# A change to a kernel

A Trainium2 kernel in raw Bass. Each change is traced through the code before it is run; then its result is given, and at the end why.

## The inputs

From the reference program:

~~~python
kernel_name = 'mk_adaln_ffn_d2_seqx_r4_25aa64'
~~~

The reference program's inputs, by name, type and shape:

~~~text
x: float32 [32, 64, 1024]
itok_B_0_15: int32 [32]
L0_cond_weight: float32 [16, 1024, 1024]
L0_ffn_W_base: float32 [1024, 1024]
L0_ffn_b_base: float32 [1024]
L0_ffn_W_router: float32 [8, 1024]
L0_ffn_lora_A: float32 [8, 16, 1024]
L0_ffn_lora_B: float32 [8, 1024, 16]
L1_cond_weights: float32 [16, 64, 64]
L1_ffn_up: float32 [16, 64, 256]
L1_ffn_down: float32 [16, 256, 64]
L1_ffn_perm: int32 [1024]
~~~

## The kernel

This version passes the check below.

~~~python
from contextlib import ExitStack
import concourse.bass as bass
from concourse import mybir
F32 = mybir.dt.float32
F32R = mybir.dt.float32r
I32 = mybir.dt.int32
ALU = mybir.AluOpType
ACT = mybir.ActivationFunctionType
AX_X = mybir.AxisListType.X
P = 128
SEQS, TOK, D = 32, 64, 1024
IDS = 16
EXPERTS, RANK = 8, 16
HEADS, HD, HIDDEN = 16, 64, 256
ER = EXPERTS * RANK
AR = ER + EXPERTS
KT = D // P
PAIRS = SEQS // 2
GSEQ = 8
GP = GSEQ // 2
GROUPS = SEQS // GSEQ
GT = GSEQ * TOK
STEPS = KT
LAST = GROUPS * STEPS
XBUF = 4
HALF = D // 2
BIG = -3.0e38
SEQ_BITS = 5
CS = KT // 2
def build(nc, xT, x_seq, ids, adapters, w_base, b_base, lora_a_router, lora_b, mix, up, down, perm, out):
    ctx = ExitStack()
    with ctx:
        def sem(name):
            return ctx.enter_context(nc.semaphore(name))
        start = (nc.sbuf_base + P - 1) // P * P
        used = [0]
        def region(kib):
            used[0] += int(kib * 1024)
            return start + used[0] - int(kib * 1024)
        def at(offset, name, shape, dt=F32):
            return nc.alloc_sbuf_tensor_at(name, shape, dt, offset=offset)
        weights_at = region(64)
        ring = at(weights_at, "ring", [P, KT, 2, D])
        base_t = at(weights_at, "base_t", [P, KT, 2, KT, P], F32R)
        c_at = region(64)
        c_all = at(c_at, "c_all", [P, KT, SEQS * TOK])
        c_lo = at(c_at, "c_lo", [P, KT, SEQS * TOK], F32R)
        split_at = region(32)
        base_rows = at(split_at, "base_rows", [P, KT, KT, P])
        c_hi = at(split_at, "c_hi", [P, KT, GT], F32R)
        b_hi = at(split_at + 4 * 4096, "b_hi", [P, KT, P], F32R)
        hw_hi = at(split_at + 5 * 4096, "hw_hi", [P, GT], F32R)
        x_in_at = region(8)
        x_in = at(x_in_at, "x_in", [P, 2, 2, KT, TOK])
        up_raw = at(x_in_at, "up_raw", [P, 2, HIDDEN])
        up_hi = at(x_in_at + 2048, "up_hi", [P, 2, HIDDEN], F32R)
        up_lo = at(x_in_at + 4096, "up_lo", [P, 2, HIDDEN], F32R)
        down_sb = at(x_in_at + 6144, "down_sb", [P, 2, 2, 2, HD])
        c_tok_at = region(8)
        c_tok = at(c_tok_at, "c_tok", [P, D])
        my_id = at(c_tok_at, "my_id", [SEQS, 1], I32)
        all_ids = at(c_tok_at + 128, "all_ids", [SEQS, SEQS], I32)
        my_number = at(c_tok_at + 256, "my_number", [SEQS, 1])
        number = at(c_tok_at + 384, "number", [SEQS, SEQS])
        my_key = at(c_tok_at + 512, "my_key", [SEQS, 1])
        all_keys = at(c_tok_at + 640, "all_keys", [SEQS, SEQS])
        smaller = at(c_tok_at + 768, "smaller", [SEQS, SEQS])
        rank = at(c_tok_at + 896, "rank", [SEQS, 1])
        placed = at(c_tok_at + 1024, "placed", [SEQS, SEQS])
        ones = at(c_tok_at + 1152, "ones", [SEQS, P])
        c_pair = at(c_tok_at + 4096, "c_pair", [P, KT, P])
        act_sb = at(c_tok_at, "act_sb", [P, 4, GT])
        ar_at = region(4.25)
        ar_sb = at(ar_at, "ar_sb", [P, KT, AR])
        y_split = at(ar_at, "y_split", [P, 2, GT], F32R)
        hw_at, b_at = region(8), region(4)
        hw_t = at(hw_at, "hw_t", [P, SEQS * TOK])
        hw_lo = at(hw_at, "hw_lo", [P, SEQS * TOK], F32R)
        b_rows = at(b_at, "b_rows", [P, KT, ER])
        b_lo = at(b_at, "b_lo", [P, KT, P], F32R)
        xres = at(region(8), "xres", [P, XBUF, GT])
        x1_tok = at(region(2), "x1_tok", [P, GT])
        mix_at = region(4)
        mix_sb = at(mix_at, "mix_sb", [P, 2, GP, P])
        h_l = at(mix_at + 2048, "h_l", [P, AR])
        hw = at(mix_at + 2048 + 544, "hw", [P, ER])
        small = [at(mix_at + 2048 + 544 + 512 + 32 * i, f"small{i}", [P, EXPERTS]) for i in range(7)]
        ident = at(region(0.5), "ident", [P, P])
        bias = at(region(0.03125), "bias", [P, KT])
        perm_sb = at(region(0.03125), "perm_sb", [P, KT], I32)
        row_in = at(region(0.03125), "row_in", [P, KT], I32)
        row_out = at(region(0.03125), "row_out", [P, KT], I32)
        ids_sb = at(region(0.125), "ids_sb", [1, SEQS], I32)
        order = at(region(0.5), "order", [1, 4, SEQS], I32)
        ahead = at(region(0.03125), "ahead", [P, EXPERTS])
        score, first, second, rest, mixw = small[:5]
        m1, m2, gap, th, best1, best2, w1, w2 = (
            (small[5] if i < 4 else small[6])[:, 2 * (i % 4):2 * (i % 4) + 1] for i in range(8))
        assert used[0] <= nc.sbuf_usable_end - start
        banks = [ctx.enter_context(nc.psum_tensor(f"bank{i}", [P, GT], F32)) for i in range(8)]
        acc = [banks[0:2], banks[2:4]]
        turn_ps, router_ps, hw_ps = banks[4:6], banks[6], banks[7]
        base_ps = [banks[4:6], banks[2:4]]
        b_ps = banks[0:2]
        sorted_ps = banks[7]
        u_ps, c_ps, tr_ps, y_ps, d_ps = banks[0:4], banks[4], banks[5], banks[6], banks[7]
        ids_in, sort_ids_in, perm_in, ar_in, b_in, bias_in, mix_in, up_in = (
            sem(n) for n in ("ids_in", "sort_ids_in", "perm_in", "ar_in", "b_in", "bias_in", "mix_in", "up_in"))
        base_in = [sem(f"base_in{j}") for j in range(KT)]
        x_in_in = [sem(f"x_in_in{i}") for i in range(2)]
        slot_in = [[sem(f"slot_in{z}_{k}") for k in range(KT)] for z in range(2)]
        xres_in = [sem(f"xres_in{i}") for i in range(XBUF)]
        stored = [sem(f"stored{i}") for i in range(XBUF)]
        down_in = [sem(f"down_in{i}") for i in range(2)]
        waited = sem("waited")
        mix_cleared = sem("mix_cleared")
        ident_ok, consts, number_ok, sorting, placed_ok, sorted_done, order_ok = (
            sem(n) for n in ("ident_ok", "consts", "number_ok", "sorting", "placed_ok", "sorted_done", "order_ok"))
        rows_ok, row_in_step, row_out_step = (sem(n) for n in ("rows_ok", "row_in_step", "row_out_step"))
        b_tr, b_hi_ok, b_ok, base_tr, base_turned, base_hi_ok, base_ok = (
            sem(n) for n in ("b_tr", "b_hi_ok", "b_ok", "base_tr", "base_turned", "base_hi_ok", "base_ok"))
        block_done, c_tok_ok, turn_done, c_pair_ok, c_kept, last_kept = (
            sem(n) for n in ("block_done", "c_tok_ok", "turn_done", "c_pair_ok", "c_kept", "last_kept"))
        router_done, gap_ok, tanh_ok, chain, hw_ok, hw_tr_done, hw_t_ok = (
            sem(n) for n in ("router_done", "gap_ok", "tanh_ok", "chain", "hw_ok", "hw_tr_done", "hw_t_ok"))
        part_used, c_hi_ok, c_lo_ok, hw_hi_ok, hw_lo_ok, up_hi_ok, up_ok = (
            sem(n) for n in ("part_used", "c_hi_ok", "c_lo_ok", "hw_hi_ok", "hw_lo_ok", "up_hi_ok", "up_ok"))
        c_done, x1_ok, tr_done, x1_tok_ok, y_done, y_hi_ok, y_ok = (
            sem(n) for n in ("c_done", "x1_ok", "tr_done", "x1_tok_ok", "y_done", "y_hi_ok", "y_ok"))
        u_done, act_ok, d_done, fin_ok = (sem(n) for n in ("u_done", "act_ok", "d_done", "fin_ok"))
        x_rows = xT.rearrange("d (g t) -> (d g) t", t=GT)
        out_rows = out.rearrange("d (g t) -> (d g) t", t=GT)
        bias_rows = b_base.rearrange("(d a) -> d a", a=1)
        def over_steps(eng, step):
            step(0, 0)
            step(0, 1)
            with eng.Fori(0, GROUPS - 1) as g:
                for j in range(2, STEPS + 2):
                    step(g + j // STEPS, j % STEPS)
            for j in range(2, STEPS):
                step(GROUPS - 1, j)
        def last_seqs(eng):
            return [eng.value_load(order[0:1, 2, (z + 1) * PAIRS - 1:(z + 1) * PAIRS], min_val=0, max_val=SEQS - 1)
                    for z in range(2)]
        def c_bank(g, j):
            return u_ps[3] if early(g, j, 2) and j == 1 else c_ps
        def early(g, j, n):
            return isinstance(g, int) and g * STEPS + j < n
        block = ctx.enter_context(nc.Block())
        @block.sync
        def _(sp):
            sp.dma_start(perm_sb[:, :], perm).then_inc(perm_in, 16)
            sp.dma_start(my_id[:, :], ids.rearrange("(s a) -> s a", a=1)).then_inc(sort_ids_in, 16)
            sp.dma_start(ids_sb[:, :], ids.rearrange("(a s) -> a s", a=1)).then_inc(ids_in, 16)
            sp.wait_ge(order_ok, 1)
            def of_order(row, t, z, most):
                return sp.value_load(order[0:1, row, bass.ds(t + z * PAIRS, 1)], min_val=0, max_val=most)
            def load_pair(t, half):
                for z in range(2):
                    seq = of_order(2, t, z, SEQS - 1)
                    sp.dma_start(x_in[:, half, z, :, :],
                                 x_seq[bass.ds(seq, 1), :, :, :].rearrange("a p k t -> p (a k) t")) \
                        .then_inc(x_in_in[half], 16)
                which = [of_order(1, t, z, IDS - 1) for z in range(2)]
                changed = None if isinstance(t, int) and t == 0 else [of_order(3, t, z, 1) for z in range(2)]
                def rows(z, k):
                    sp.dma_start(ring[:, k, z, :], adapters[bass.ds(which[z], 1), k * P:(k + 1) * P, :]
                                 .rearrange("a p o -> p (a o)")).then_inc(slot_in[z][k], 16)
                for k in range(KT):
                    for z in range(2):
                        if changed is None:
                            rows(z, k)
                            continue
                        with sp.If(changed[z]):
                            sp.wait_ge(block_done, (t - 1) * KT + k + 1)
                            rows(z, k)
                        with sp.Else():
                            sp.wait_ge(slot_in[z][k], t * 16)
                            sp.sem_inc(slot_in[z][k], 16)
            load_pair(0, 0)
            load_pair(1, 1)
            with sp.Fori(1, PAIRS // 2) as i:
                for half in range(2):
                    sp.wait_ge(block_done, (i * 2 + half - 1) * KT)
                    load_pair(i * 2 + half, half)
            def load_up(j):
                for z in range(2):
                    sp.dma_start(up_raw[z * HD:(z + 1) * HD, :, :],
                                 up[:, 2 * j * HIDDEN:(2 * j + 2) * HIDDEN].rearrange("d (h m) -> d h m", h=2)) \
                        .then_inc(up_in, 16)
            def load_down(j):
                sp.dma_start(down_sb[:, j % 2, :, :, :], down[:, 2 * j:2 * j + 2, :, :]).then_inc(down_in[j % 2], 16)
            def load_mix(g, p):
                which = [sp.value_load(ids_sb[0:1, bass.ds(g * GSEQ + 2 * p + z, 1)], min_val=0, max_val=IDS - 1)
                         for z in range(2)]
                for z in range(2):
                    sp.dma_start(mix_sb[z * TOK:(z + 1) * TOK, bass.ds(g % 2, 1), p, z * TOK:(z + 1) * TOK],
                                 mix[bass.ds(which[z], 1), :, :].rearrange("a c d -> c a d")).then_inc(mix_in, 16)
            sp.wait_ge(ids_in, 16)
            sp.wait_ge(consts, 2)
            for p in range(GP):
                load_mix(0, p)
            sp.wait_ge(block_done, PAIRS * KT)
            load_up(0)
            load_down(0)
            load_down(1)
            sp.wait_ge(mix_cleared, 1)
            def steps(g, more):
                for j in range(STEPS):
                    if more or j + 1 < STEPS:
                        sp.wait_ge(up_ok, g * STEPS + j + 1)
                        load_up((j + 1) % STEPS)
                    if more and 2 <= j < 2 + GP:
                        if j == 2:
                            sp.wait_ge(y_done, g * STEPS + 1)
                        load_mix(g + 1, j - 2)
                    if more or j + 2 < STEPS:
                        sp.wait_ge(d_done, g * STEPS + j + 1)
                        load_down((j + 2) % STEPS)
            with sp.Fori(0, GROUPS - 1) as g:
                steps(g, True)
            steps(GROUPS - 1, False)
        @block.gpsimd
        def _(pool):
            def on_its_own():
                pool.sem_inc(waited, 1)
            def gather(dst, table, rows, signal):
                pool.indirect_dma_start(dst, None, table, bass.IndirectOffsetOnAxis(ap=rows, axis=0)) \
                    .then_inc(signal, 16)
            def next_row(rows, stepped, j, n):
                pool.tensor_scalar(rows[:, j:j + 1], rows[:, j:j + 1], 1, None, ALU.add).then_inc(stepped, 1)
                pool.wait_ge(stepped, n + 1)
                on_its_own()
            pool.iota(number[:, :], pattern=[[1, SEQS]], base=0, channel_multiplier=0,
                      allow_small_or_imprecise_dtypes=True).then_inc(number_ok, 1)
            pool.iota(my_number[:, :], pattern=[[0, 1]], base=0, channel_multiplier=1,
                      allow_small_or_imprecise_dtypes=True).then_inc(number_ok, 1)
            pool.memset(ones[:, :], 1.0).then_inc(number_ok, 1)
            pool.memset(ident[:, :], 0.0).then_inc(ident_ok, 1)
            pool.wait_ge(ident_ok, 1)
            pool.affine_select(out=ident[:, :], in_=ident[:, :], compare_op=ALU.not_equal, fill=1.0, base=0,
                               pattern=[[-1, P]], channel_multiplier=1).then_inc(ident_ok, 1)
            pool.iota(ahead[:, :], pattern=[[-1, EXPERTS]], base=EXPERTS, channel_multiplier=0,
                      allow_small_or_imprecise_dtypes=True).then_inc(consts, 1)
            pool.memset(mix_sb[:, 0, :, :], 0.0).then_inc(consts, 1)
            pool.sem_inc(c_kept, 2)
            pool.wait_ge(perm_in, 16)
            for j in range(KT):
                gather(base_rows[:, j, :, :].rearrange("p k o -> p (k o)"), w_base, perm_sb[:, j:j + 1], base_in[j])
            def keep_pair(t):
                seqs = [pool.value_load(order[0:1, 2, bass.ds(t + z * PAIRS, 1)], min_val=0, max_val=SEQS - 1)
                        for z in range(2)]
                pool.wait_ge(c_pair_ok, t * 2 + 2)
                on_its_own()
                for z in range(2):
                    pool.tensor_copy(c_all[:, :, bass.ds(seqs[z] * TOK, TOK)], c_pair[:, :, z * TOK:(z + 1) * TOK]) \
                        .then_inc(c_kept, 1)
            pool.wait_ge(order_ok, 1)
            keep_pair(0)
            for j in range(KT):
                gather(b_rows[:, j, :], lora_b, perm_sb[:, j:j + 1], b_in)
            for j in range(KT):
                gather(bias[:, j:j + 1], bias_rows, perm_sb[:, j:j + 1], bias_in)
            pool.wait_ge(rows_ok, 2)
            for s in range(XBUF):
                next_row(row_in, row_in_step, s, s)
                gather(xres[:, s, :], x_rows, row_in[:, s:s + 1], xres_in[s])
            with pool.Fori(1, PAIRS - 1) as t:
                keep_pair(t)
            pool.wait_ge(hw_t_ok, PAIRS * 2)
            pool.memset(mix_sb[:, 1, :, :], 0.0).then_inc(mix_cleared, 1)
            def store(g, j):
                next_row(row_out, row_out_step, j, g * STEPS + j)
                pool.wait_ge(fin_ok, g * STEPS + j + 1)
                on_its_own()
                pool.indirect_dma_start(out_rows, bass.IndirectOffsetOnAxis(ap=row_out[:, j:j + 1], axis=0),
                                        xres[:, j % XBUF, :], None).then_inc(stored[j % XBUF], 16)
            def refill(g, j):
                b, nj = j % XBUF, (j + XBUF) % STEPS
                next_row(row_in, row_in_step, nj, g * STEPS + j + XBUF)
                pool.wait_ge(stored[b], (g * (STEPS // XBUF) + j // XBUF + 1) * 16)
                on_its_own()
                gather(xres[:, b, :], x_rows, row_in[:, nj:nj + 1], xres_in[b])
            with pool.Fori(0, GROUPS - 1) as g:
                for j in range(STEPS):
                    store(g, j)
                    refill(g, j)
            for j in range(STEPS):
                store(GROUPS - 1, j)
                if j < STEPS - XBUF:
                    refill(GROUPS - 1, j)
            for b in range(XBUF):
                pool.wait_ge(stored[b], GROUPS * (STEPS // XBUF) * 16)
        @block.tensor
        def _(pe):
            def transposes(dst, srcs, signal):
                for i, src in enumerate(srcs):
                    last = pe.transpose(dst[i // 4][:, (i % 4) * P:(i % 4 + 1) * P], src, ident[:, :])
                last.then_inc(signal, 1)
            def adapter_blocks(i, half, ks):
                t = i * 2 + half
                for k in ks:
                    if k == 0:
                        pe.wait_ge(x_in_in[half], i * 32 + 32)
                    for z in range(2):
                        pe.wait_ge(slot_in[z][k], t * 16 + 16)
                    for h in range(2):
                        for z in range(2):
                            last = pe.matmul(acc[half][h][z * TOK:(z + 1) * TOK, :], x_in[:, half, z, k, :],
                                             ring[:, k, z, h * HALF:(h + 1) * HALF],
                                             start=(k == 0), stop=(k == KT - 1), skip_group_check=True)
                    last.then_inc(block_done, 1)
            def turn(t):
                pe.wait_ge(c_tok_ok, t * 2 + 2)
                transposes(turn_ps, [c_tok[:, k * P:(k + 1) * P] for k in range(KT)], turn_done)
            def router(t):
                pe.wait_ge(c_pair_ok, t * 2 + 2)
                for k in range(KT):
                    last = pe.matmul(router_ps[:, 0:AR], c_pair[:, k, :], ar_sb[:, k, :],
                                     start=(k == 0), stop=(k == KT - 1))
                last.then_inc(router_done, 1)
            def turn_hw(t):
                pe.wait_ge(hw_ok, t + 1)
                pe.transpose(hw_ps[:, 0:P], hw[:, :], ident[:, :]).then_inc(hw_tr_done, 1)
            def turn_base(j):
                pe.wait_ge(base_in[j], 16)
                if j >= 2:
                    pe.wait_ge(base_turned, j - 1)
                transposes(base_ps[j % 2], [base_rows[:, j, k, :] for k in range(KT)], base_tr)
            def pair(i, half):
                t = i * 2 + half
                adapter_blocks(i, half, range(0, 2))
                turn(t - 1)
                adapter_blocks(i, half, range(2, 4))
                router(t - 1)
                adapter_blocks(i, half, range(4, 8))
                turn_hw(t - 1)
            pe.wait_ge(placed_ok, 1)
            pe.matmul(sorted_ps[:, 0:SEQS], ones[:, :], placed[:, :], start=True, stop=True).then_inc(sorted_done, 1)
            pe.wait_ge(ident_ok, 2)
            for j in range(KT // 2):
                turn_base(j)
            for k in range(KT // 2):
                adapter_blocks(0, 0, [k])
                turn_base(KT // 2 + k)
            adapter_blocks(0, 0, range(KT // 2, KT))
            pe.wait_ge(base_turned, KT)
            pe.wait_ge(ar_in, 16)
            with pe.Fori(0, PAIRS // 2 - 1) as i:
                pair(i, 1)
                pair(i + 1, 0)
            adapter_blocks(PAIRS // 2 - 1, 1, range(0, 2))
            turn(PAIRS - 2)
            pe.wait_ge(b_in, KT * 16)
            transposes(b_ps, [b_rows[:, j, :] for j in range(KT)], b_tr)
            adapter_blocks(PAIRS // 2 - 1, 1, range(2, 4))
            router(PAIRS - 2)
            adapter_blocks(PAIRS // 2 - 1, 1, range(4, 8))
            turn_hw(PAIRS - 2)
            turn(PAIRS - 1)
            router(PAIRS - 1)
            def base(g, j, part):
                if part == 0 and not early(g, j, 2):
                    pe.wait_ge(x1_ok, g * STEPS + j)
                ks = range(part * KT // CS, (part + 1) * KT // CS)
                if j == 0:
                    pe.wait_ge(c_hi_ok, g * CS + part + 1)
                for k in ks:
                    for w in range(2):
                        pe.matmul(c_bank(g, j)[:, :], base_t[:, j, w, k, :],
                                  c_hi[:, k, :], start=(k == 0 and w == 0), stop=False)
                if j == 0:
                    pe.wait_ge(c_lo_ok, g * CS + part + 1)
                for k in ks:
                    last = pe.matmul(c_bank(g, j)[:, :], base_t[:, j, 0, k, :], c_lo[:, k, bass.ds(g * GT, GT)],
                                     start=False, stop=False)
                if j == STEPS - 1:
                    last.then_inc(part_used, 1)
            def lora(g, j):
                if j == 0:
                    pe.wait_ge(hw_lo_ok, g + 1)
                pe.matmul(c_bank(g, j)[:, :], b_hi[:, j, :], hw_hi[:, :], start=False, stop=False)
                pe.matmul(c_bank(g, j)[:, :], b_lo[:, j, :], hw_hi[:, :], start=False, stop=False)
                pe.matmul(c_bank(g, j)[:, :], b_hi[:, j, :], hw_lo[:, bass.ds(g * GT, GT)],
                          start=False, stop=True).then_inc(c_done, 1)
            def to_tokens(j):
                transposes([tr_ps], [xres[:, j % XBUF, p * P:(p + 1) * P] for p in range(GP)], tr_done)
            def mix_tokens(g, j):
                pe.wait_ge(x1_tok_ok, g * STEPS + j + 1)
                if j == 0:
                    pe.wait_ge(mix_in, (g + 1) * (GSEQ * 16))
                for p in range(GP):
                    last = pe.matmul(y_ps[:, p * P:(p + 1) * P], x1_tok[:, p * P:(p + 1) * P],
                                     mix_sb[:, bass.ds(g % 2, 1), p, :].rearrange("c a d -> c (a d)"),
                                     start=True, stop=True)
                last.then_inc(y_done, 1)
            def up_heads(g, j):
                pe.wait_ge(up_ok, g * STEPS + j + 1)
                for head in range(2):
                    pe.wait_ge(y_ok, (g * STEPS + j) * 2 + head + 1)
                    for m in range(2):
                        for w in (up_hi, up_lo):
                            last = pe.matmul(u_ps[2 * head + m][:, :], w[:, head, m * P:(m + 1) * P],
                                             y_split[:, head, :], start=(w is up_hi), stop=(w is up_lo))
                        last.then_inc(u_done, 1)
            def down_heads(g, j):
                pe.wait_ge(act_ok, (g * STEPS + j) * 4 + 4)
                pe.wait_ge(down_in[j % 2], (g * (STEPS // 2) + j // 2 + 1) * 16)
                for m in range(2):
                    for head in range(2):
                        last = pe.matmul(d_ps[head * HD:(head + 1) * HD, :], down_sb[:, j % 2, head, m, :],
                                         act_sb[:, 2 * head + m, :], start=(m == 0), stop=(m == 1),
                                         skip_group_check=True)
                last.then_inc(d_done, 1)
            def first_step():
                for part in range(CS):
                    base(0, 0, part)
                base(0, 1, 0)
                base(0, 1, 1)
                turn_hw(PAIRS - 1)
                base(0, 1, 2)
                pe.wait_ge(b_ok, 1)
                lora(0, 0)
            def second_step():
                pe.wait_ge(x1_ok, 1)
                to_tokens(0)
                base(0, 1, 3)
                lora(0, 1)
                mix_tokens(0, 0)
                pe.wait_ge(x1_ok, 2)
                up_heads(0, 0)
                pe.wait_ge(base_ok, KT)
            def step(g, j):
                if early(g, j, 1):
                    first_step()
                    return
                if early(g, j, 2):
                    second_step()
                    return
                g1, j1 = (g, j - 1) if j >= 1 else (g - 1, STEPS - 1)
                g2, j2 = (g, j - 2) if j >= 2 else (g - 1, STEPS + j - 2)
                base(g, j, 0)
                to_tokens(j1)
                base(g, j, 1)
                down_heads(g2, j2)
                mix_tokens(g1, j1)
                base(g, j, 2)
                base(g, j, 3)
                lora(g, j)
                up_heads(g1, j1)
            pe.wait_ge(base_ok, 6)
            over_steps(pe, step)
            pe.wait_ge(x1_ok, LAST)
            to_tokens(STEPS - 1)
            mix_tokens(GROUPS - 1, STEPS - 1)
            down_heads(GROUPS - 1, STEPS - 2)
            up_heads(GROUPS - 1, STEPS - 1)
            pe.wait_ge(fin_ok, LAST - 1)
            down_heads(GROUPS - 1, STEPS - 1)
        @block.scalar
        def _(act):
            act.dma_start(all_ids[:, :], ids.rearrange("(a s) -> a s", a=1).broadcast_to([SEQS, SEQS])) \
                .then_inc(sort_ids_in, 16)
            act.dma_start(ar_sb[:, :, :], lora_a_router.rearrange("(k p) e -> p k e", p=P)).then_inc(ar_in, 16)
            def out_of_acc(t, half):
                act.wait_ge(block_done, (t + 1) * KT)
                nc.scalar.copy(c_tok[:, 0:HALF], acc[half][0][:, :]).then_inc(c_tok_ok, 1)
            def turned(t):
                act.wait_ge(turn_done, t + 1)
                act.wait_ge(c_kept, t * 2 + 2)
                nc.scalar.copy(c_pair[:, 0:KT // 2, :], turn_ps[0][:, :].rearrange("p (k t) -> p k t", t=P)) \
                    .then_inc(c_pair_ok, 1)
            def keep_last(half, seqs):
                for z in range(2):
                    nc.scalar.copy(c_all[:, half * KT // 2:(half + 1) * KT // 2, bass.ds(seqs[z] * TOK, TOK)],
                                   turn_ps[half][:, :].rearrange("p (k z t) -> p k z t", z=2, t=TOK)[:, :, z, :]) \
                        .then_inc(last_kept, 1)
            def tanh(t):
                act.wait_ge(gap_ok, t + 1)
                nc.scalar.activation(th, gap, ACT.Tanh, scale=0.5).then_inc(tanh_ok, 1)
            def base_leading(j):
                act.wait_ge(block_done, (PAIRS - 1) * KT + j + 1)
                nc.scalar.copy(base_t[:, j, 0, :, :], base_rows[:, j, :, :]).then_inc(base_hi_ok, 1)
            def pair(t, half):
                out_of_acc(t, half)
                turned(t)
                tanh(t)
            for j in range(KT):
                act.wait_ge(base_tr, j + 1)
                for h in range(2):
                    last = nc.scalar.copy(base_rows[:, j, h * KT // 2:(h + 1) * KT // 2, :],
                                          base_ps[j % 2][h][:, :].rearrange("p (k o) -> p k o", o=P))
                last.then_inc(base_turned, 1)
            pair(0, 0)
            with act.Fori(0, PAIRS // 2 - 2) as i:
                pair(i * 2 + 1, 1)
                pair(i * 2 + 2, 0)
            pair(PAIRS - 3, 1)
            out_of_acc(PAIRS - 2, 0)
            turned(PAIRS - 2)
            for j in range(0, 4):
                base_leading(j)
            tanh(PAIRS - 2)
            for j in range(4, 6):
                base_leading(j)
            act.wait_ge(b_tr, 1)
            act.wait_ge(base_ok, 5)
            for h in range(2):
                last = nc.scalar.copy(b_hi[:, h * KT // 2:(h + 1) * KT // 2, :],
                                      b_ps[h][:, :].rearrange("p (j o) -> p j o", o=P))
            last.then_inc(b_hi_ok, 1)
            seqs = last_seqs(act)
            out_of_acc(PAIRS - 1, 1)
            turned(PAIRS - 1)
            keep_last(0, seqs)
            def c_leading(g, part):
                ks = slice(part * KT // CS, (part + 1) * KT // CS)
                if not (isinstance(g, int) and g == 0):
                    act.wait_ge(part_used, (g - 1) * CS + part + 1)
                nc.scalar.copy(c_hi[:, ks, :], c_all[:, ks, bass.ds(g * GT, GT)]).then_inc(c_hi_ok, 1)
            def hw_leading(g):
                nc.scalar.copy(hw_hi[:, :], hw_t[:, bass.ds(g * GT, GT)]).then_inc(hw_hi_ok, 1)
            def gelu(g, j, i):
                act.wait_ge(u_done, (g * STEPS + j) * 4 + i + 1)
                nc.scalar.activation(act_sb[:, i, :], u_ps[i][:, :], ACT.Gelu).then_inc(act_ok, 1)
            def x1_tokens(g, j):
                act.wait_ge(tr_done, g * STEPS + j + 1)
                nc.scalar.copy(x1_tok[:, :], tr_ps[:, :]).then_inc(x1_tok_ok, 1)
            def up_leading(g, j):
                act.wait_ge(up_in, (g * STEPS + j) * 32 + 32)
                nc.scalar.copy(up_hi[:, :, :], up_raw[:, :, :]).then_inc(up_hi_ok, 1)
            def y_leading(g, j):
                act.wait_ge(y_done, g * STEPS + j + 1)
                for head in range(2):
                    nc.scalar.copy(y_split[0:HD, head, :], y_ps[head * HD:(head + 1) * HD, :]).then_inc(y_hi_ok, 1)
            def step(g, j):
                g1, j1 = (g, j - 1) if j >= 1 else (g - 1, STEPS - 1)
                g2, j2 = (g, j - 2) if j >= 2 else (g - 1, STEPS + j - 2)
                if early(g, j, 1):
                    act.wait_ge(base_ok, 6)
                    act.wait_ge(c_kept, PAIRS * 2)
                    act.wait_ge(last_kept, 4)
                    for part in range(CS):
                        c_leading(g, part)
                    tanh(PAIRS - 1)
                    act.wait_ge(hw_t_ok, PAIRS * 2)
                    hw_leading(g)
                    base_leading(6)
                    base_leading(7)
                elif j == 0:
                    act.wait_ge(c_done, g * STEPS)
                    hw_leading(g)
                splits = j == STEPS - 1 and not (isinstance(g, int) and g == GROUPS - 1)
                if not early(g, j, 2):
                    for i in range(4):
                        gelu(g2, j2, i)
                if splits:
                    c_leading(g + 1, 0)
                if not early(g, j, 1):
                    x1_tokens(g1, j1)
                if splits:
                    c_leading(g + 1, 1)
                if not early(g, j, 1):
                    up_leading(g1, j1)
                    y_leading(g1, j1)
                if splits:
                    c_leading(g + 1, 2)
                    c_leading(g + 1, 3)
            over_steps(act, step)
            for i in range(3):
                gelu(GROUPS - 1, STEPS - 2, i)
            x1_tokens(GROUPS - 1, STEPS - 1)
            gelu(GROUPS - 1, STEPS - 2, 3)
            up_leading(GROUPS - 1, STEPS - 1)
            y_leading(GROUPS - 1, STEPS - 1)
            for i in range(4):
                gelu(GROUPS - 1, STEPS - 1, i)
        @block.vector
        def _(dve):
            LINKS = 13
            n_sort = [0]
            def sorted_by(ins):
                n_sort[0] += 1
                ins.then_inc(sorting, 1)
                dve.wait_ge(sorting, n_sort[0])
            shift = float(1 << SEQ_BITS)
            dve.wait_ge(sort_ids_in, 32)
            dve.wait_ge(number_ok, 3)
            nc.vector.scalar_tensor_tensor(out=my_key[:, :], in0=my_id[:, :], scalar=shift, in1=my_number[:, :],
                                           op0=ALU.mult, op1=ALU.add)
            sorted_by(nc.vector.scalar_tensor_tensor(out=all_keys[:, :], in0=all_ids[:, :], scalar=shift,
                                                     in1=number[:, :], op0=ALU.mult, op1=ALU.add))
            sorted_by(nc.vector.tensor_scalar(smaller[:, :], all_keys[:, :], my_key[:, 0:1], None, ALU.is_lt))
            sorted_by(nc.vector.reduce_sum(rank[:, :], smaller[:, :], AX_X))
            nc.vector.tensor_scalar(placed[:, :], number[:, :], rank[:, 0:1], my_key[:, 0:1], ALU.is_equal, ALU.mult) \
                .then_inc(placed_ok, 1)
            dve.wait_ge(sorted_done, 1)
            sorted_by(nc.vector.tensor_copy(order[:, 0, :], sorted_ps[0:1, 0:SEQS]))
            nc.vector.tensor_scalar(order[:, 2, :], order[:, 0, :], SEQS - 1, None, ALU.bitwise_and)
            sorted_by(nc.vector.tensor_scalar(order[:, 1, :], order[:, 0, :], SEQ_BITS, None, ALU.logical_shift_right))
            sorted_by(nc.vector.tensor_tensor(order[:, 3, 1:SEQS], order[:, 1, 1:SEQS], order[:, 1, 0:SEQS - 1],
                                              ALU.not_equal))
            nc.vector.memset(order[:, 3, 0:1], 1)
            nc.vector.memset(order[:, 3, PAIRS:PAIRS + 1], 1).then_inc(order_ok, 1)
            dve.wait_ge(perm_in, 16)
            for rows in (row_in, row_out):
                nc.vector.tensor_scalar(rows[:, :], perm_sb[:, :], GROUPS, -1, ALU.mult, ALU.add).then_inc(rows_ok, 1)
            dve.wait_ge(consts, 2)
            def out_of_acc(t, half):
                dve.wait_ge(block_done, (t + 1) * KT)
                nc.vector.tensor_copy(c_tok[:, HALF:D], acc[half][1][:, :]).then_inc(c_tok_ok, 1)
            def turned(t):
                dve.wait_ge(turn_done, t + 1)
                dve.wait_ge(c_kept, t * 2 + 2)
                nc.vector.tensor_copy(c_pair[:, KT // 2:KT, :],
                                      turn_ps[1][:, :].rearrange("p (k t) -> p k t", t=P)) \
                    .then_inc(c_pair_ok, 1)
            def route(t):
                n = [0]
                def link(ins):
                    n[0] += 1
                    ins.then_inc(chain, 1)
                    dve.wait_ge(chain, t * LINKS + n[0])
                logits = h_l[:, ER:AR]
                dve.wait_ge(router_done, t + 1)
                link(nc.vector.tensor_copy(h_l[:, :], router_ps[:, 0:AR]))
                link(nc.vector.reduce_max(m1, logits, AX_X))
                link(nc.vector.scalar_tensor_tensor(out=score[:, :], in0=logits, scalar=m1,
                                                    in1=ahead[:, :], op0=ALU.is_equal, op1=ALU.mult))
                link(nc.vector.reduce_max(best1, score[:, :], AX_X))
                link(nc.vector.tensor_scalar(first[:, :], score[:, :], best1, None, ALU.is_equal))
                link(nc.vector.scalar_tensor_tensor(out=rest[:, :], in0=first[:, :], scalar=BIG,
                                                    in1=logits, op0=ALU.mult, op1=ALU.add))
                link(nc.vector.reduce_max(m2, rest[:, :], AX_X))
                nc.vector.tensor_tensor(gap, m1, m2, ALU.subtract).then_inc(gap_ok, 1)
                link(nc.vector.scalar_tensor_tensor(out=score[:, :], in0=rest[:, :], scalar=m2,
                                                    in1=ahead[:, :], op0=ALU.is_equal, op1=ALU.mult))
                link(nc.vector.reduce_max(best2, score[:, :], AX_X))
                link(nc.vector.tensor_scalar(second[:, :], score[:, :], best2, None, ALU.is_equal))
                dve.wait_ge(tanh_ok, t + 1)
                nc.vector.tensor_scalar(w1, th, 1.0, None, ALU.add)
                link(nc.vector.tensor_scalar(w2, th, -1.0, 1.0, ALU.mult, ALU.add))
                link(nc.vector.tensor_scalar(mixw[:, :], first[:, :], w1, None, ALU.mult))
                link(nc.vector.scalar_tensor_tensor(out=mixw[:, :], in0=second[:, :], scalar=w2,
                                                    in1=mixw[:, :], op0=ALU.mult, op1=ALU.add))
                nc.vector.tensor_tensor(hw[:, :].rearrange("p (e r) -> p e r", r=RANK),
                                        h_l[:, 0:ER].rearrange("p (e r) -> p e r", r=RANK),
                                        mixw[:, :].rearrange("p (e a) -> p e a", a=1).broadcast_to([P, EXPERTS, RANK]),
                                        ALU.mult).then_inc(hw_ok, 1)
                assert n[0] == LINKS
            def hw_turned(t):
                seqs = [dve.value_load(order[0:1, 2, bass.ds(t + z * PAIRS, 1)], min_val=0, max_val=SEQS - 1)
                        for z in range(2)]
                dve.wait_ge(hw_tr_done, t + 1)
                for z in range(2):
                    nc.vector.tensor_copy(hw_t[:, bass.ds(seqs[z] * TOK, TOK)], hw_ps[:, z * TOK:(z + 1) * TOK]) \
                        .then_inc(hw_t_ok, 1)
            def keep_last(half, seqs):
                for z in range(2):
                    nc.vector.tensor_copy(c_all[:, half * KT // 2:(half + 1) * KT // 2, bass.ds(seqs[z] * TOK, TOK)],
                                          turn_ps[half][:, :].rearrange("p (k z t) -> p k z t", z=2, t=TOK)[:, :, z, :]) \
                        .then_inc(last_kept, 1)
            def base_rest(j):
                dve.wait_ge(base_hi_ok, j + 1)
                nc.vector.tensor_tensor(base_t[:, j, 1, :, :], base_rows[:, j, :, :],
                                        base_t[:, j, 0, :, :].bitcast(F32), ALU.subtract).then_inc(base_ok, 1)
            def pair(t, half):
                out_of_acc(t, half)
                turned(t)
                route(t)
                hw_turned(t)
            out_of_acc(0, 0)
            turned(0)
            route(0)
            hw_turned(0)
            with dve.Fori(0, PAIRS // 2 - 2) as i:
                pair(i * 2 + 1, 1)
                pair(i * 2 + 2, 0)
            pair(PAIRS - 3, 1)
            out_of_acc(PAIRS - 2, 0)
            turned(PAIRS - 2)
            for j in range(0, 4):
                base_rest(j)
            route(PAIRS - 2)
            for j in range(4, 6):
                base_rest(j)
            seqs = last_seqs(dve)
            out_of_acc(PAIRS - 1, 1)
            turned(PAIRS - 1)
            keep_last(1, seqs)
            hw_turned(PAIRS - 2)
            dve.wait_ge(b_hi_ok, 1)
            for h in range(2):
                ks = slice(h * KT // 2, (h + 1) * KT // 2)
                last = nc.vector.tensor_tensor(b_lo[:, ks, :], b_ps[h][:, :].rearrange("p (j o) -> p j o", o=P),
                                               b_hi[:, ks, :].bitcast(F32), ALU.subtract)
            last.then_inc(b_ok, 1)
            dve.wait_ge(bias_in, KT * 16)
            def c_rest(g, part):
                ks = slice(part * KT // CS, (part + 1) * KT // CS)
                dve.wait_ge(c_hi_ok, g * CS + part + 1)
                nc.vector.tensor_tensor(c_lo[:, ks, bass.ds(g * GT, GT)], c_all[:, ks, bass.ds(g * GT, GT)],
                                        c_hi[:, ks, :].bitcast(F32), ALU.subtract).then_inc(c_lo_ok, 1)
            def hw_rest(g):
                dve.wait_ge(hw_hi_ok, g + 1)
                nc.vector.tensor_tensor(hw_lo[:, bass.ds(g * GT, GT)], hw_t[:, bass.ds(g * GT, GT)],
                                        hw_hi[:, :].bitcast(F32), ALU.subtract).then_inc(hw_lo_ok, 1)
            def layer0_out(g, j):
                b = j % XBUF
                dve.wait_ge(c_done, g * STEPS + j + 1)
                dve.wait_ge(xres_in[b], (g * (STEPS // XBUF) + j // XBUF + 1) * 16)
                nc.vector.scalar_tensor_tensor(out=xres[:, b, :], in0=c_bank(g, j)[:, :], scalar=bias[:, j:j + 1],
                                               in1=xres[:, b, :], op0=ALU.add, op1=ALU.add).then_inc(x1_ok, 1)
            def up_rest(g, j):
                dve.wait_ge(up_hi_ok, g * STEPS + j + 1)
                nc.vector.tensor_tensor(up_lo[:, :, :], up_raw[:, :, :], up_hi[:, :, :].bitcast(F32),
                                        ALU.subtract).then_inc(up_ok, 1)
            def y_rest(g, j):
                for head in range(2):
                    dve.wait_ge(y_hi_ok, (g * STEPS + j) * 2 + head + 1)
                    nc.vector.tensor_tensor(y_split[HD:P, head, :], y_ps[head * HD:(head + 1) * HD, :],
                                            y_split[0:HD, head, :].bitcast(F32), ALU.subtract).then_inc(y_ok, 1)
            def result(g, j):
                b = j % XBUF
                dve.wait_ge(d_done, g * STEPS + j + 1)
                nc.vector.tensor_tensor(xres[:, b, :], d_ps[:, :], xres[:, b, :], ALU.add).then_inc(fin_ok, 1)
            def step(g, j):
                g1, j1 = (g, j - 1) if j >= 1 else (g - 1, STEPS - 1)
                g2, j2 = (g, j - 2) if j >= 2 else (g - 1, STEPS + j - 2)
                if early(g, j, 1):
                    for part in range(CS):
                        c_rest(g, part)
                    route(PAIRS - 1)
                    hw_turned(PAIRS - 1)
                if j == 0:
                    hw_rest(g)
                splits = j == STEPS - 1 and not (isinstance(g, int) and g == GROUPS - 1)
                if splits:
                    c_rest(g + 1, 0)
                    c_rest(g + 1, 1)
                if not early(g, j, 2):
                    result(g2, j2)
                if not early(g, j, 1):
                    up_rest(g1, j1)
                    y_rest(g1, j1)
                if splits:
                    c_rest(g + 1, 2)
                layer0_out(g, j)
                if splits:
                    c_rest(g + 1, 3)
                if early(g, j, 2) and j == 1:
                    base_rest(6)
                    base_rest(7)
            over_steps(dve, step)
            up_rest(GROUPS - 1, STEPS - 1)
            y_rest(GROUPS - 1, STEPS - 1)
            result(GROUPS - 1, STEPS - 2)
            result(GROUPS - 1, STEPS - 1)
def kernel(x, itok_B_0_15, L0_cond_weight, L0_ffn_W_base, L0_ffn_b_base, L0_ffn_W_router, L0_ffn_lora_A,
           L0_ffn_lora_B, L1_cond_weights, L1_ffn_up, L1_ffn_down, L1_ffn_perm):
    import numpy as np
    import concourse.bacc as bacc
    from concourse.bass_utils import run_bass_kernel_spmd
    x, L0_cond_weight, lora_a, lora_b, router, up, down = (
        np.asarray(a) for a in (x, L0_cond_weight, L0_ffn_lora_A, L0_ffn_lora_B, L0_ffn_W_router, L1_ffn_up, L1_ffn_down))
    arrays = {
        "xT": x.reshape(SEQS * TOK, D).T,
        "x_seq": x.reshape(SEQS, TOK, KT, P).transpose(0, 3, 2, 1),
        "ids": np.asarray(itok_B_0_15),
        "adapters": L0_cond_weight.transpose(0, 2, 1),
        "w_base": np.asarray(L0_ffn_W_base),
        "b_base": np.asarray(L0_ffn_b_base),
        "lora_a_router": np.concatenate([lora_a.reshape(ER, D), router], axis=0).T,
        "lora_b": lora_b.transpose(1, 0, 2).reshape(D, ER),
        "mix": np.asarray(L1_cond_weights),
        "up": up.transpose(1, 0, 2).reshape(HD, HEADS * HIDDEN),
        "down": down.reshape(HEADS, 2, P, HD).transpose(2, 0, 1, 3),
        "perm": np.asarray(L1_ffn_perm).reshape(KT, P).T,
    }
    arrays = {k: np.ascontiguousarray(a) for k, a in arrays.items()}
    nc = bacc.Bacc("TRN2", target_bir_lowering=False, num_devices=1)
    args = [nc.dram_tensor(f"{k}_dram", a.shape, mybir.dt.from_np(a.dtype), kind="ExternalInput").ap()
            for k, a in arrays.items()]
    out = nc.dram_tensor("out_dram", (D, SEQS * TOK), F32, kind="ExternalOutput").ap()
    build(nc, *args, out)
    result = run_bass_kernel_spmd(nc, [{f"{k}_dram": a for k, a in arrays.items()}], core_ids=[0])
    return result.results[0]["out_dram"].T.reshape(SEQS, TOK, D)
~~~

## The check

Each version is built for the chip and then run in the instruction-level simulator with its race detector on. The run must end, and the outputs must be finite and agree with the reference within bounds. A version can fail by a data race, a semaphore race, a deadlock, NaN or inf, wrong values, a read of memory that it has not written, or a refusal by the build. The simulator fills memory that was never written with NaN and refuses most reads of bytes that still belong to an earlier tile.

## Change 1, to the kernel above

~~~diff
--- before.py
+++ after.py
@@ -68,6 +68,7 @@
         rank = at(c_tok_at + 896, "rank", [SEQS, 1])
         placed = at(c_tok_at + 1024, "placed", [SEQS, SEQS])
         ones = at(c_tok_at + 1152, "ones", [SEQS, P])
+        counts = at(c_tok_at + 2048, "counts", [1, 2, 2, PAIRS])
         c_pair = at(c_tok_at + 4096, "c_pair", [P, KT, P])
         act_sb = at(c_tok_at, "act_sb", [P, 4, GT])
         ar_at = region(4.25)
@@ -91,7 +92,7 @@
         row_in = at(region(0.03125), "row_in", [P, KT], I32)
         row_out = at(region(0.03125), "row_out", [P, KT], I32)
         ids_sb = at(region(0.125), "ids_sb", [1, SEQS], I32)
-        order = at(region(0.5), "order", [1, 4, SEQS], I32)
+        order = at(region(0.625), "order", [1, 5, SEQS], I32)
         ahead = at(region(0.03125), "ahead", [P, EXPERTS])
         score, first, second, rest, mixw = small[:5]
         m1, m2, gap, th, best1, best2, w1, w2 = (
@@ -116,6 +117,7 @@
         mix_cleared = sem("mix_cleared")
         ident_ok, consts, number_ok, sorting, placed_ok, sorted_done, order_ok = (
             sem(n) for n in ("ident_ok", "consts", "number_ok", "sorting", "placed_ok", "sorted_done", "order_ok"))
+        loads_ok = sem("loads_ok")
         rows_ok, row_in_step, row_out_step = (sem(n) for n in ("rows_ok", "row_in_step", "row_out_step"))
         b_tr, b_hi_ok, b_ok, base_tr, base_turned, base_hi_ok, base_ok = (
             sem(n) for n in ("b_tr", "b_hi_ok", "b_ok", "base_tr", "base_turned", "base_hi_ok", "base_ok"))
@@ -166,17 +168,23 @@
                 def rows(z, k):
                     sp.dma_start(ring[:, k, z, :], adapters[bass.ds(which[z], 1), k * P:(k + 1) * P, :]
                                  .rearrange("a p o -> p (a o)")).then_inc(slot_in[z][k], 16)
-                for k in range(KT):
-                    for z in range(2):
-                        if changed is None:
+                def rows_of(lists):
+                    for k in range(KT):
+                        if changed is not None:
+                            sp.wait_ge(block_done, (t - 1) * KT + k + 1)
+                        for z in lists:
                             rows(z, k)
-                            continue
-                        with sp.If(changed[z]):
-                            sp.wait_ge(block_done, (t - 1) * KT + k + 1)
-                            rows(z, k)
-                        with sp.Else():
-                            sp.wait_ge(slot_in[z][k], t * 16)
-                            sp.sem_inc(slot_in[z][k], 16)
+                if changed is None:
+                    rows_of((0, 1))
+                    return
+                with sp.If(changed[0]):
+                    with sp.If(changed[1]):
+                        rows_of((0, 1))
+                    with sp.Else():
+                        rows_of((0,))
+                with sp.Else():
+                    with sp.If(changed[1]):
+                        rows_of((1,))
             load_pair(0, 0)
             load_pair(1, 1)
             with sp.Fori(1, PAIRS // 2) as i:
@@ -297,13 +305,15 @@
                 for i, src in enumerate(srcs):
                     last = pe.transpose(dst[i // 4][:, (i % 4) * P:(i % 4 + 1) * P], src, ident[:, :])
                 last.then_inc(signal, 1)
-            def adapter_blocks(i, half, ks):
-                t = i * 2 + half
+            def landings(t):
+                return [pe.value_load(order[0:1, 4, bass.ds(t + z * PAIRS, 1)], min_val=16, max_val=16 * PAIRS)
+                        for z in range(2)]
+            def adapter_blocks(i, half, ks, landed):
                 for k in ks:
                     if k == 0:
                         pe.wait_ge(x_in_in[half], i * 32 + 32)
                     for z in range(2):
-                        pe.wait_ge(slot_in[z][k], t * 16 + 16)
+                        pe.wait_ge(slot_in[z][k], landed[z])
                     for h in range(2):
                         for z in range(2):
                             last = pe.matmul(acc[half][h][z * TOK:(z + 1) * TOK, :], x_in[:, half, z, k, :],
@@ -329,11 +339,12 @@
                 transposes(base_ps[j % 2], [base_rows[:, j, k, :] for k in range(KT)], base_tr)
             def pair(i, half):
                 t = i * 2 + half
-                adapter_blocks(i, half, range(0, 2))
+                landed = landings(t)
+                adapter_blocks(i, half, range(0, 2), landed)
                 turn(t - 1)
-                adapter_blocks(i, half, range(2, 4))
+                adapter_blocks(i, half, range(2, 4), landed)
                 router(t - 1)
-                adapter_blocks(i, half, range(4, 8))
+                adapter_blocks(i, half, range(4, 8), landed)
                 turn_hw(t - 1)
             pe.wait_ge(placed_ok, 1)
             pe.matmul(sorted_ps[:, 0:SEQS], ones[:, :], placed[:, :], start=True, stop=True).then_inc(sorted_done, 1)
@@ -341,21 +352,23 @@
             for j in range(KT // 2):
                 turn_base(j)
             for k in range(KT // 2):
-                adapter_blocks(0, 0, [k])
+                adapter_blocks(0, 0, [k], (16, 16))
                 turn_base(KT // 2 + k)
-            adapter_blocks(0, 0, range(KT // 2, KT))
+            adapter_blocks(0, 0, range(KT // 2, KT), (16, 16))
+            pe.wait_ge(loads_ok, 1)
             pe.wait_ge(base_turned, KT)
             pe.wait_ge(ar_in, 16)
             with pe.Fori(0, PAIRS // 2 - 1) as i:
                 pair(i, 1)
                 pair(i + 1, 0)
-            adapter_blocks(PAIRS // 2 - 1, 1, range(0, 2))
+            landed = landings(PAIRS - 1)
+            adapter_blocks(PAIRS // 2 - 1, 1, range(0, 2), landed)
             turn(PAIRS - 2)
             pe.wait_ge(b_in, KT * 16)
             transposes(b_ps, [b_rows[:, j, :] for j in range(KT)], b_tr)
-            adapter_blocks(PAIRS // 2 - 1, 1, range(2, 4))
+            adapter_blocks(PAIRS // 2 - 1, 1, range(2, 4), landed)
             router(PAIRS - 2)
-            adapter_blocks(PAIRS // 2 - 1, 1, range(4, 8))
+            adapter_blocks(PAIRS // 2 - 1, 1, range(4, 8), landed)
             turn_hw(PAIRS - 2)
             turn(PAIRS - 1)
             router(PAIRS - 1)
@@ -602,6 +615,15 @@
                                               ALU.not_equal))
             nc.vector.memset(order[:, 3, 0:1], 1)
             nc.vector.memset(order[:, 3, PAIRS:PAIRS + 1], 1).then_inc(order_ok, 1)
+            dve.wait_ge(order_ok, 1)
+            sorted_by(nc.vector.tensor_copy(counts[:, 0, :, :], order[:, 3, :].rearrange("a (z t) -> a z t", z=2)))
+            for n in range(4):
+                a, b, d = n % 2, (n + 1) % 2, 1 << n
+                sorted_by(nc.vector.tensor_copy(counts[:, b, :, 0:d], counts[:, a, :, 0:d]))
+                sorted_by(nc.vector.tensor_tensor(counts[:, b, :, d:PAIRS], counts[:, a, :, d:PAIRS],
+                                                  counts[:, a, :, 0:PAIRS - d], ALU.add))
+            nc.vector.tensor_scalar(order[:, 4, :].rearrange("a (z t) -> a z t", z=2), counts[:, 0, :, :], 16.0, None,
+                                    ALU.mult).then_inc(loads_ok, 1)
             dve.wait_ge(perm_in, 16)
             for rows in (row_in, row_out):
                 nc.vector.tensor_scalar(rows[:, :], perm_sb[:, :], GROUPS, -1, ALU.mult, ALU.add).then_inc(rows_ok, 1)
~~~

### Trace

1. Hunks in order.
- `counts` [1,2,2,PAIRS] fp32 at `c_tok_at + 2048`, 256 bytes, inside `c_tok`.
- `order` grows to five rows, region 0.625 KiB.
- New semaphore `loads_ok`.
- `load_pair`: per-slot If/Else replaced by nested Ifs around whole row loops. The branch that waited `slot_in >= t*16` and bumped it by 16 is gone.
- PE: `landings(t)` loads two wait values from `order` row 4. `adapter_blocks` takes `landed`; pair 0 uses (16, 16). PE waits `loads_ok` before the loop.
- DVE: a prefix sum of row 3 in `counts`, times 16 into row 4, then `loads_ok`.

2. Space. `order` needs 5*32*4 = 640 bytes = 0.625 KiB, exact. In bytes the regions are 65536+65536+32768+8192+8192+4352+8192+4096+8192+2048+4096 = 211200. Then `ident` 512, `bias`, `perm_sb`, `row_in`, `row_out` 128, `ids_sb` 128, `order` 640, `ahead` 32: total 212640. The Trainium skill's page "SBUF — State Buffer" gives 224 KiB less a 16 KiB scratch, about 208 KiB = 212992 bytes. That leaves 352 bytes for `start`, which is rounded to 128. `nc.sbuf_base` is not printed; a base of up to 256 fits. A small residual risk remains.

3. Prefix sum by hand. Row 3 is copied to `counts[0]` as two lists of 16.
- n=0: a=0, b=1, d=1. Copy 0:1, add 1:16 with 0:15.
- n=1: a=1, b=0, d=2. n=2: a=0, b=1, d=4. n=3: a=1, b=0, d=8.
- Each trip writes all 16 entries of b, and the final result is in `counts[0]`, which the scaling reads. Source and destination never overlap. Every write goes through `sorted_by`, whose `n_sort` continues from the earlier value with no other incrementer. Values are at most 16, then 256: exact in fp32, and within `max_val=16 * PAIRS`. Entry 0 is 1, giving the minimum 16.

4. Is row 3 complete when copied? `order[:, 3, 1:SEQS]` is waited by `sorted_by`. The two memsets follow, the second with `order_ok`, and DVE waits `order_ok >= 1`. The first memset has no increment of its own, but it precedes the second on DVE. The page "VectorE: DVE Perf Modes" says that the next op does not start until the pipe empties, warns that this alone does not make a read-after-write safe, and states that a semaphore or one intervening op removes the stale read. Both stand here between the first memset and the copy.

5. Shapes and operands. `order[:, 3, :]` is [1,32], rearranged to [1,2,16] against `counts[:, 0, :, :]` [1,2,16]; int32 to fp32 is a conversion on DVE in SBUF. The `16.0` multiply goes fp32 to int32 in row 4. All start at partition 0, so quadrants agree. The PE `value_load` reads int32, as on the other engines; a one-element slice at `t + z*PAIRS` stays at or below 31.

6. Does `counts` collide with `c_tok`? ACT writes `c_tok[:, 0:HALF]`, bytes 0..2047. DVE writes `c_tok[:, HALF:D]`, bytes 2048..4095, which covers `counts`. Nothing earlier occupies 2048..2303: `ones` ends at 1152+512 = 1664. The one overlap is therefore DVE against DVE. The last read of `counts` is the scaling instruction, and `out_of_acc(0, 0)` writes later. `block_done >= 8` does not depend on `loads_ok`, so no semaphore links them. Could the write overtake the read? The page "TensorE: Matmul & The Clock Gate" calls the DVE queue strict FIFO, and the pipe empties before the next op; the two `rows_ok` instructions also lie between. A later write cannot reach memory before the earlier read in that order. The PE's read of `c_tok` follows `c_tok_ok`. This is an ordered write after read.

7. Semaphore values on the slots. List z, slot k gets 16 at t=0, then 16 only where `changed[z]` is 1, which is row 3 at `t + z*PAIRS`. Row 4 is 16 times the prefix sum of those same flags including t. If list 0 has flags 1,0,1: the waits are 16, 16, 32 and the totals issued are 16, 16, 32. At t=15 both total 16 times the number of loads. Pair 0's constant (16, 16) matches.

8. Can a wait be met by another load's increments? The load for t is issued after `sp.wait_ge(block_done, (t - 1) * KT + k + 1)`. PE makes that increment after passing the wait for t-1, which required the slot's previous load in full. So one load is in flight per slot, and the previous one has landed. An unchanged t waits on a value already reached, while a load of slot k for t' > t needs block k of pair t'-1 >= t finished. No ambiguity.

9. Removed waits: `slot_in[z][k] >= t*16` in the Else. It guarded only the software bump after the DMA increments, and the bump is gone too. `block_done` formerly sat inside each changed slot; now it is once per k in each branch that loads. With neither list changed nothing is issued. Branches (1,1), (1,0), (0,1) cover all loads; each `Else` directly follows its `If`. How the builder lays out nested Ifs on one engine is not printed.

10. Ring against `base_t`. `base_t[:, j]` is 8192 bytes, the same as slot j of both lists. ACT's `base_leading(j)` waits `(PAIRS - 1) * KT + j + 1`, after PE's t=15 reads of slot j, and PE waited for the final load by its count. `x_in` reuse still has `sp.wait_ge(block_done, (i * 2 + half - 1) * KT)`.

11. Deadlock? PE needs `loads_ok` after pair 0. DVE reaches it after `sorted_done`, made by PE's first matmul, and its own `sorting` increments. ACT's `base_tr` work does not need `loads_ok`. At t=1, SP waits `block_done >= k+1`, produced by pair 0, which of `load_pair`'s loads needs only t=0's. At t=15 the highest wait is 14*8+8 = 120, supplied by pair 14. No cycle appears.

12. Read of row 4: PE's first `landings(1)` comes after `pe.wait_ge(loads_ok, 1)`, and no later instruction writes `order`.

13. Weighing. The riskiest new access is `counts` under the DVE half of `c_tok`, closed by DVE queue order before `out_of_acc(0, 0)`. The new PE waits are closed by `block_done` and matching counts. Leftover doubt lies in the 352-byte margin and nested branches. The forecast is a pass.

Verdict before the run: it passes the check (chance of passing: 84 in 100).

### Result

The version failed with a data race.

~~~text
RaceCondition: Single-core race (core 0)
WRITE(c_tok_62) without proper synchronization with prior op READ(counts_73) which is DVE instruction #21, but this WRITE is only synchronized with DVE instructions through #20.
Prior Instruction I-4401 : DVE TensorScalarPtr wait:S[sorting]>=15 out=[dt.int32@order_100_set+128:[[160, 1], [1, 32]]] in=[dt.float32@counts_73_set:[[64, 1], [1, 32]], 16] op0=AluOpType.mult reverse0=False op1=AluOpType.bypass reverse1=False apply_transpose=False is_tensor_scalar_addr=False is_scalar_tensor_tensor=False is_tensor_tensor_scan=False negate_second_output=False  update:S[loads_ok]++1
Current Instruction I-4407 : DVE TensorCopy wait:S[block_done]>=8 out=[dt.float32@c_tok_62_set+512:[[1024, 128], [1, 512]]] in=[dt.float32@bank1_set:[[512, 128], [1, 512]]]  update:S[c_tok_ok]++1
~~~

## Trying a fix

The write I-4407 is `out_of_acc(0, 0)` on DVE: `c_tok` from element 512, byte 2048, after `block_done` >= 8. The prior read I-4401 is the scaling of `counts` into `order` row 4, DVE instruction #21. `counts` lies at `c_tok_at + 2048`, so the bytes coincide. Its wait, `sorting` >= 15, counts six earlier links plus nine of the prefix sum and covers the work only through #20. Instruction #21 raises `loads_ok` alone, and DVE never waits for that; PE does, but only after pair 0's last `block_done`. Step 6 takes queue order for completion. The placement of `counts` set this off. A repair that leaves `counts` there must put the read's completion before the write. A DVE wait on `loads_ok` does so and keeps the placement, since little space remains elsewhere.

~~~diff
--- before.py
+++ after.py
@@ -625,4 +625,5 @@
             nc.vector.tensor_scalar(order[:, 4, :].rearrange("a (z t) -> a z t", z=2), counts[:, 0, :, :], 16.0, None,
                                     ALU.mult).then_inc(loads_ok, 1)
+            dve.wait_ge(loads_ok, 1)
             dve.wait_ge(perm_in, 16)
             for rows in (row_in, row_out):
~~~

The scaling instruction raises `loads_ok` to 1 on completion, so every later DVE write to `c_tok` now follows its read. Nothing else raises that semaphore, and the wait needs only earlier DVE work, so no cycle arises. No space is added. The remaining risk is a second fault behind the first, in the nested branches or the slot counts; `block_done` orders each new load after the preceding pair's wait. A pass is likely. Chance of passing: 88 in 100.

The patched version passed the check.

The run confirms that the wait on `loads_ok` removes the reported race and that the check found no other fault behind it; the patched version was not run on a chip. It cures the fault and keeps every part of the change. It gives up issuing the two `rows_ok` instructions before the scaling completes. Placed just before `out_of_acc(0, 0)`, the same wait would keep that overlap.

## Why change 1 failed

The deciding rule comes from the message: on DVE an overwrite also needs a wait that covers the earlier instruction's read, or an explicit drain between them. Before the change, the sort scratch stayed below byte 2048, in ACT's half, ordered through `placed_ok`, PE and `block_done`.

On a chip harm is unlikely (not run): the Trainium skill calls the DVE queue strict FIFO, its measured same-engine hazards are stale reads after writes, and two instructions lie between.

The trace in hindsight. Step 6 went wrong. It found the exact pair and wrote "so no semaphore links them", then closed it with "A later write cannot reach memory before the earlier read in that order." It assumed that queue order satisfies the race detector.

The printed code argued otherwise: `sorted_by` and `link` make DVE wait on its own semaphores in the sort and in the router, and the stated check includes a race detector. The scaling was the one reader of `counts` outside that chain.

Step 6 also used "the pipe empties" unconditionally, while the Trainium skill's VectorE page adds that a next op that is not held starts earlier. Step 13 repeated the closure by queue order. Step 6 was also wrong to say "The one overlap is therefore DVE against DVE": `act_sb` starts at `c_tok_at` too, and ACT's `gelu` with `i` = 1 writes its bytes 2048 to 4095. That overlap is ordered, because ACT waits on `u_done`, which PE signals only after its wait on `loads_ok`.

The byte total of 212640 in step 2 and the 15 `sorting` increments implied by step 3 recount correctly.

To carry over. When scratch is placed under a buffer that any engine, the reader's own included, later overwrites, follow a semaphore from the last reader of the scratch to that write. For this detector, order on the DVE queue is not enough, and a signal that another engine waits on only after producing the write's own trigger does not count.
